# A change to a kernel

A Trainium2 kernel in raw Bass. Each change is traced through the code before it is run; then its result is given, and at the end why.

## The inputs

From the reference program:

~~~python
kernel_name = 'mk_conv_preact_d4_conv_nchw16_0a193b'
~~~

The reference program's inputs, by name, type and shape:

~~~text
x: float32 [8, 16, 128, 128]
L0_conv_w_attn: float32 [144, 48]
L0_conv_w_attn_proj: float32 [48, 48]
L0_conv_w_fc: float32 [192, 48]
L0_conv_w_fc_proj: float32 [48, 192]
L0_conv_conv_w: float32 [16, 48]
L0_conv_conv_b: float32 [16]
L1_conv_Wc: float32 [16, 16]
L1_conv_bc: float32 [16]
L1_conv_W1: float32 [16, 16]
L1_conv_b1: float32 [16]
L1_conv_W2: float32 [16, 16]
L1_conv_b2: float32 [16]
L1_conv_W3: float32 [16, 16]
L1_conv_b3: float32 [16]
L1_conv_W4: float32 [16, 16]
L1_conv_b4: float32 [16]
L2_conv_A: float32 [16, 16, 9, 6]
L2_conv_Bc: float32 [16, 16, 9, 4]
L3_conv_base_weight: float32 [16, 16, 9, 9]
L3_conv_spline_weight: float32 [16, 16, 9, 9, 8]
L3_conv_spline_scaler: float32 [16, 16, 9, 9]
L3_conv_bias_weight: float32 [16]
~~~

## The kernel

This version passes the check below. Parts that the changes do not touch are left out, as marked.

~~~python
import concourse.bass as bass
from concourse import mybir
from contextlib import ExitStack
F32 = mybir.dt.float32
BF16 = mybir.dt.bfloat16
I32 = mybir.dt.int32
ALU = mybir.AluOpType
ACT = mybir.ActivationFunctionType
AX = mybir.AxisListType
P = 128
NB, C, H, W = 8, 16, 128, 128
HW = H * W
GN_EPS = 1e-5
PW = W + 1
# ... lines 15 to 18 left out
SUP = NSUB * SUB
# ... lines 20 to 27 left out
DEG = 5
CG = 4
# ... lines 30 to 36 left out
        self.engine, self.sem, self.n = engine, sem, 0
# ... lines 38 to 41 left out
class Norm:
    CHUNKS = 32
    def __init__(self, nc, ctx, tag):
        def sb(name, shape):
            return ctx.enter_context(nc.sbuf_tensor(f"{tag}_{name}", shape, F32))
# ... lines 47 to 96 left out
EMB = 3 * C
SETS = 2
# ... lines 99 to 110 left out
T_WIDTHS = (3, 3, 2, 2)
C_GROUPS = {"conv": (2, "out"), "mlp": (6, "mlp"), "proj": (6, "attn")}
class Plan:
# ... lines 114 to 122 left out
    def ring(self, groups):
# ... lines 124 to 132 left out
        at, n = {"first": 0}, sizes[-1] if self.first else 0
        for name, (size, of) in groups.items():
# ... lines 135 to 150 left out
def norm0(nc, x, pair, g0):
    ROWS = 32
    with ExitStack() as ctx:
        def sb(name, shape, dt=F32):
            return ctx.enter_context(nc.sbuf_tensor(name, shape, dt))
        def sem(name):
            return ctx.enter_context(nc.semaphore(name))
# ... lines 158 to 162 left out
        with nc.Block() as block:
            @block.sync
            def _(sp):
                for k in range(8):
                    sp.dma_start(X[:, k * HW // 8:(k + 1) * HW // 8], x[:, k * HW // 8:(k + 1) * HW // 8]).then_inc(x_in[k], 16)
                norm.sync_part(sp, pair)
                for k in range(H // ROWS):
                    sp.wait_ge(ready, 3 * (k + 1))
                    sp.dma_start(g0[:, k * ROWS:(k + 1) * ROWS, :], G[:, k * ROWS:(k + 1) * ROWS, :]).then_inc(stored, 16)
                sp.wait_ge(stored, H // ROWS * 16)
            @block.vector
            def _(dve):
                v = nc.vector
                link = Chain(dve, chain)
                norm.vector_part(dve, link, lambda k, n: X[:, k * n:(k + 1) * n],
                                 lambda e, k: e.wait_ge(x_in[k // 4], 16))
                x3 = X[:].rearrange("p (h w) -> p h w", w=W)
                for k in range(H // ROWS):
                    r = slice(k * ROWS, (k + 1) * ROWS)
                    for to, of in ((slice(1, W + 1), slice(0, W)), (slice(0, 1), slice(W - 1, W)), (slice(W + 1, W + 2), slice(0, 1))):
                        v.tensor_scalar(G[:, r, to], x3[:, r, of], norm.rstd[:], norm.shift[:], ALU.mult, ALU.add).then_inc(ready, 1)
            @block.tensor
            def _(pe):
                norm.tensor_part(pe)
            @block.scalar
            def _(act):
                norm.scalar_part(act)
def layer0(nc, io, g0, x1):
    with ExitStack() as ctx:
        def sb(name, shape, dt=F32):
            return ctx.enter_context(nc.sbuf_tensor(name, shape, dt))
        def ps(name, shape):
            return ctx.enter_context(nc.psum_tensor(name, shape, F32))
        def sem(name):
            return ctx.enter_context(nc.semaphore(name))
# ... lines 198 to 206 left out
        TB = sb("a_tb", [P, F2, W + 2])
# ... lines 208 to 243 left out
        with nc.Block() as block:
# ... lines 245 to 248 left out
            def _(sp):
# ... lines 250 to 252 left out
                at = 0
# ... lines 254 to 256 left out
                for pair in range(NPAIR):
                    if pair:
                        sp.wait_ge(n1, pair * NCHUNK * 5)
                    for s in range(SETS):
                        rows = g0[(pair * SETS + s) * C:(pair * SETS + s + 1) * C]
                        for i in range(3):
                            to = TB[:, s * EMB + i * C:s * EMB + (i + 1) * C, :]
                            lo, hi = max(0, 1 - i), min(H, H + 1 - i)
                            sp.dma_start(to[lo:hi], rows[:, lo + i - 1:hi + i - 1, :].rearrange("c h w -> h c w")).then_inc(tb_in, 16)
                            if i != 1:
                                edge, of = (0, H - 1) if i == 0 else (H - 1, 0)
# ... lines 268 to 281 left out
            def _(pe):
# ... lines 283 to 380 left out
            def _(dve):
# ... lines 382 to 536 left out
            def _(pool):
                g_ = nc.gpsimd
                def body(p):
                    if not p.attn:
                        return
                    k = p.chunk
                    pool.wait_ge(q_read, k * TW + TW + 2)
                    pool.wait_ge(c_read, p.c_base + 2)
                    for d in (-2, 2):
                        query_key(g_, d).then_inc(sc_p, 1)
                    for d in range(3):
                        y = PR[:, 3 * d, :]
                        for e in (1, 2):
                            pool.wait_ge(val_v, k * 9 + 3 * d + e + 1 + 9)
                            if e == 2:
                                pool.wait_ge(val_p, k * 6 + 2 * d + 1)
                            g_.tensor_tensor(y, y, PR[:, 3 * d + e, :], ALU.add).then_inc(val_p, 1)
                steps(pool, body)
            @block.scalar
            def _(act):
                s_ = nc.scalar
# ... lines 558 to 567 left out
                def gelu(p, g):
                    kb = p.behind
                    act.wait_ge(c_made, p.c_base + (p.c_at["mlp"] + g - 1 if g >= 2 else 0))
                    for m in range(3):
                        n = g * 3 + m
                        act.wait_ge(f_made, kb * 18 + n + 1)
                        s_.activation(G[:, g % 2, m, :], fps[:, n % 2, :], ACT.Gelu).then_inc(f_read, 1)
                def square_tokens(k, parity):
                    act.wait_ge(n1, k * 5 + 3)
                    s_.activation(hA[:], Tc[:, parity], ACT.Square).then_inc(n1_sq, 1)
# ... lines 578 to 580 left out
                def read_qkv(k, ws):
                    for w in ws:
                        act.wait_ge(q_made, k * TW + w + 1)
                        s_.activation(QKV[:, w, :], qps[:, w % 2, 0:3 * F2], ACT.Copy).then_inc(q_read, 1)
                def read_tokens(p, name, g):
                    at, n = sum(T_WIDTHS[:g]), T_WIDTHS[g]
                    read_t(p, name, g, hAT[:, at:at + n, :], n)
                def square_residual(p, d):
                    act.wait_ge(c_read, p.c_base + p.c_at["proj"] + 2 * d + 2 + 2)
                    s_.activation(hB[:, d], x1c[:, d], ACT.Square).then_inc(n2_sq, 1)
                def square_out(p, d):
                    act.wait_ge(c_read, p.c_base + p.c_at["mlp"] + 6 + 2)
                    s_.activation(squares()[:, d * CW:(d + 1) * CW, :], x2c[:, d], ACT.Square).then_inc(n3_sq, 1)
                def body(p):
# ... lines 595 to 623 left out
                    if p.attn:
                        act.wait_ge(soft, k * 9 + 6)
                        s_.activation(At[:], At[:], ACT.Exp, scale=float(HEAD) ** -0.5).then_inc(soft_exp, 1)
# ... lines 627 to 649 left out
def layer1(nc, x1, x2, pw, pair, w1):
    TILE = 1024
    NT = HW // TILE
    LOADS = 8
    with ExitStack() as ctx:
        def sb(name, shape, dt=F32):
            return ctx.enter_context(nc.sbuf_tensor(name, shape, dt))
        def sem(name):
            return ctx.enter_context(nc.semaphore(name))
        X = sb("l1_x", [P, HW])
        with ExitStack() as ctx1:
            def sb1(name, shape, dt=F32):
                return ctx1.enter_context(nc.sbuf_tensor(name, shape, dt))
# ... lines 663 to 670 left out
            bias = sb1("l1_bias", [P, 2])
# ... lines 672 to 692 left out
            with nc.Block() as block:
                @block.sync
                def _(sp):
                    for k in range(LOADS):
                        n = HW // LOADS
                        sp.dma_start(X[:, k * n:(k + 1) * n], x1[:, k * n:(k + 1) * n]).then_inc(x_in[k], 16)
                    norm.sync_part(sp, pair)
                    sp.dma_start(mats[:], w1[0]).then_inc(w_in, 16)
                    sp.dma_start(vecs[:], w1[1]).then_inc(w_in, 16)
                    for k in range(4):
                        n = HW // 4
                        sp.wait_ge(out_done, (k + 1) * NT // 4)
                        sp.dma_start(x2[:, k * n:(k + 1) * n], X[:, k * n:(k + 1) * n]).then_inc(stored, 16)
                    sp.wait_ge(stored, 4 * 16)
                @block.vector
                def _(dve):
# ... lines 709 to 727 left out
                    v.tensor_scalar(G[:], X[:], norm.rstd[:], norm.shift[:], ALU.mult, ALU.add).then_inc(g_ready, 1)
                    with dve.Fori(0, NT // 2) as it:
                        for j in range(2):
                            at = it * (2 * TILE) + j * TILE
                            dve.wait_ge(gates_ready, it * 2 + j + 1)
                            v.scalar_tensor_tensor(gate[:, j, 0, :], gate[:, j, 0, :], 1.0, gate[:, j, 1, :],
                                                   ALU.add, ALU.add).then_inc(sum_done, 1)
                            dve.wait_ge(sum_done, it * 2 + j + 1)
                            v.tensor_tensor(mix[:, j, :], gate[:, j, 0, :], G[:, bass.ds(at, TILE)],
                                            ALU.mult).then_inc(mix_ready, 1)
                            dve.wait_ge(out_made, it * 2 + j + 1)
                            xt = X[:, bass.ds(at, TILE)]
                            v.scalar_tensor_tensor(xt, ops[:].rearrange("p a n -> p (a n)"), vecs[:, 4:5], xt,
                                                   ALU.add, ALU.add).then_inc(out_done, 1)
                @block.tensor
                def _(pe):
# ... lines 744 to 751 left out
                    with pe.Fori(0, NT // 2) as it:
                        for j in range(2):
                            at = it * (2 * TILE) + j * TILE
# ... lines 755 to 766 left out
                def _(act):
                    s = nc.scalar
                    act.sem_inc(tanh_done, 2)
                    norm.scalar_part(act)
                    act.wait_ge(g_ready, 1)
                    with act.Fori(0, NT // 2) as it:
                        for j in range(2):
                            act.wait_ge(mix_ready, it * 2 + j - 1 + 2)
                            for m in range(2):
                                act.wait_ge(pre_made, it * 4 + j * 2 + m + 1)
                                s.activation(gate[:, j, m, :], gps[:, m, :, :].rearrange("p a n -> p (a n)"),
                                             ACT.Tanh, bias=bias[:, m:m + 1]).then_inc(tanh_done, 1)
                            act.wait_ge(tanh_done, it * 4 + j * 2 + 2 + 2)
                            s.activation(gate[:, j, :, :], gate[:, j, :, :], ACT.Sigmoid).then_inc(gates_ready, 1)
        powers(nc, ctx, X, pw, pair)
def powers(nc, ctx, X, pw, pair):
# ... lines 783 to 786 left out
    with ExitStack() as ctx2:
        def sb(name, shape, dt=F32):
            return ctx2.enter_context(nc.sbuf_tensor(name, shape, dt))
        def sem(name):
            return ctx2.enter_context(nc.semaphore(name))
# ... lines 792 to 799 left out
        zeroed = sem("pw_zeroed")
# ... lines 801 to 807 left out
        with nc.Block() as block:
            @block.sync
            def _(sp):
                for u in range(BUF):
                    sp.sem_inc(stored[u], 16)
                norm.sync_part(sp, pair)
                lines = pw.rearrange("t c i (b n) -> t i b c n", b=NB)
                with sp.Fori(0, NCH // BUF) as it:
                    for u in range(BUF):
                        k = it * BUF + u
                        for part, (t, ready) in enumerate(((hi, hi_ready), (mid, mid_ready), (lo, lo_ready))):
                            sp.wait_ge(ready, k * DEG + DEG)
                            for i in range(DEG):
                                sp.dma_start(lines[part, i, :, :, bass.ds(k * CH, CH)], t[:, u, i, :]).then_inc(stored[u], 16)
                for u in range(BUF):
                    sp.wait_ge(stored[u], NCH // BUF * STORES * 16 + 16)
            @block.gpsimd
            def _(pool):
                nc.gpsimd.memset(GP[:], 0.0).then_inc(zeroed, 1)
            @block.vector
            def _(dve):
# ... lines 829 to 831 left out
                dve.wait_ge(zeroed, 1)
                v.tensor_scalar(image_rows(GP), X[:].rearrange("p (h w) -> p h w", w=W), norm.rstd[:], norm.shift[:],
                                ALU.mult, ALU.add).then_inc(padded, 1)
                dve.wait_ge(padded, 1)
                with dve.Fori(0, NCH // BUF) as it:
                  for u in range(BUF):
                    k = it * BUF + u
                    g = GP[:, bass.ds(k * CH, CH)]
                    of = [g] + [up[:, i, :] for i in range(DEG - 1)]
                    for i, (a, b) in enumerate(((0, 0), (1, 0), (1, 1), (3, 0))):
                        v.tensor_tensor(up[:, i, :], of[a], of[b], ALU.mult).then_inc(up_ready, 1)
                        dve.wait_ge(up_ready, k * (DEG - 1) + i + 1)
                    for i in range(DEG):
                        dve.wait_ge(hi_ready, k * DEG + i + 1)
                        v.tensor_tensor(rest[:, i, :], of[i], hi[:, u, i, :], ALU.subtract).then_inc(rest_ready, 1)
                    dve.wait_ge(stored[u], it * (STORES * 16) + 16)
                    for i in range(DEG):
                        dve.wait_ge(mid_ready, k * DEG + i + 1)
                        v.tensor_tensor(lo[:, u, i, :], rest[:, i, :], mid[:, u, i, :], ALU.subtract).then_inc(lo_ready, 1)
                    dve.wait_ge(lo_ready, k * DEG + DEG)
            @block.tensor
            def _(pe):
                norm.tensor_part(pe)
            @block.scalar
            def _(act):
                s = nc.scalar
                norm.scalar_part(act)
                act.wait_ge(padded, 1)
                with act.Fori(0, NCH // BUF) as it:
                  for u in range(BUF):
                    k = it * BUF + u
                    act.wait_ge(stored[u], it * (STORES * 16) + 16)
                    for i in range(DEG):
                        if i:
                            act.wait_ge(up_ready, k * (DEG - 1) + i)
                        src = up[:, i - 1, :] if i else GP[:, bass.ds(k * CH, CH)]
                        s.activation(hi[:, u, i, :], src, ACT.Copy).then_inc(hi_ready, 1)
                    for i in range(DEG):
                        act.wait_ge(rest_ready, k * DEG + i + 1)
                        s.activation(mid[:, u, i, :], rest[:, i, :], ACT.Copy).then_inc(mid_ready, 1)
NPP = len(AROUND) // 2
NPAIRED = NCG * NPP
# ... lines 874 to 877 left out
Q_BANKS, P_BANKS, A_RING, R_RING = 2, 3, 18, 9
# ... lines 879 to 893 left out
def layer2(nc, pw, l2w, out2):
# ... lines 895 to 898 left out
    with ExitStack() as ctx:
        def sb(name, shape, dt=F32):
            return ctx.enter_context(nc.sbuf_tensor(name, shape, dt))
        def sem(name):
            return ctx.enter_context(nc.semaphore(name))
        wst = sb("l2_wst", [KROWS, 2, wcols], BF16)
        with ExitStack() as ctx0:
# ... lines 906 to 911 left out
            with nc.Block() as block:
                @block.sync
                def _(sp):
                    for k in range(2):
                        sp.dma_start(raw[:, k, :], l2w[k]).then_inc(w_in, 16)
                    sp.dma_start(mask[:], l2w[2]).then_inc(w_in, 16)
                @block.vector
                def _(dve):
                    v = nc.vector
                    link = Chain(dve, wchain)
                    dve.wait_ge(w_in, 48)
                    for k in range(2):
                        link(v.tensor_copy(part[:], raw[:, k, :]))
                        link(v.tensor_scalar(total[:], part[:], mask[:, 0:1], None, ALU.mult))
                        for m in (1, 2):
                            link(v.tensor_tensor(raw[:, k, :], raw[:, k, :], part[:], ALU.subtract))
                            link(v.tensor_copy(part[:], raw[:, k, :]))
                            link(v.scalar_tensor_tensor(total[:], part[:], mask[:, m:m + 1], total[:], ALU.mult, ALU.add))
                        link(v.tensor_copy(wst[:, k, :], total[:]))
# ... lines 931 to 938 left out
        pps = ctx.enter_context(nc.psum_tensor("l2_pps", [P, P_BANKS, 512], F32))
# ... lines 940 to 952 left out
        o_made = sem("l2_o_made")
# ... lines 954 to 965 left out
        with nc.Block() as block:
            @block.sync
            def _(sp):
# ... lines 969 to 973 left out
                def load(g, u, made):
                    sp.wait_ge(p_made, made)
                    rows = 0
                    for x_part, times in ((0, 3), (1, 2), (2, 1)):
                        for r in range(times):
                            for cg in range(NCG):
                                src = pw[x_part, cg * CG:(cg + 1) * CG, :, bass.ds(g * SUP, SUP)].rearrange("c i n -> (c i) n")
                                sp.dma_start(mv[rows:rows + CG * DEG, u, cg, :], src).then_inc(mv_in[u], 16)
# ... lines 982 to 984 left out
                def store(n, bank):
                    sp.wait_ge(o_copied, n + 1 + 1)
                    for j in range(NSUB):
                        sp.dma_start(out2[:, bass.ds(n * SUP + j * SUB, SUB)], O[32 * j:32 * j + C, bank, :]).then_inc(stored[bank], 16)
                for g in range(SLOTS):
                    load_supertile(g, g)
                with sp.Fori(0, NSUP // BODY - 1) as it:
                    for u in range(BODY):
                        load_supertile(it * BODY + u + SLOTS, u)
                        store(it * BODY + u, (u + 1) % 2)
                for g in range(NSUP - BODY, NSUP + 1):
                    if g + SLOTS < NSUP:
                        load_supertile(g + SLOTS, g)
                    elif g + SLOTS == NSUP:
                        load(0, 0, (NSUP + 1) * NBLK * NSUB)
                    store(g, (g + 1) % 2)
# ... lines 1001 to 1003 left out
            def _(pool):
                g = nc.gpsimd
                g.memset(mv[:], 1.0).then_inc(cleared, 1)
                g.memset(S[:], 0.0).then_inc(cleared, 1)
                g.memset(O[:], 0.0).then_inc(cleared, 1)
                pool.wait_ge(cleared, 3)
                def step(it, s):
                    m = s - LAG_SQ
                    if m >= 0 and m % 2 == 0 and m % NBLK in sq_pool:
                        a = A[:, m % A_RING:m % A_RING + 2, :]
                        pool.wait_ge(root_done, it * STEPS + m + 2)
                        g.tensor_tensor(a, a, a, ALU.mult).then_inc(sq_p, 2)
                run_steps(pool, step)
            @block.tensor
            def _(pe):
                t = nc.tensor
                def product(k, s, out):
                    sub, n = divmod(s, NBLK)
# ... lines 1022 to 1025 left out
                    for cg in (2 * (n - NPAIRED), 2 * (n - NPAIRED) + 1):
                        at = NPAIRED * P + cg * P
                        last = t.matmul(out, wst[:, k, at:at + P], x[:, cg, cols],
                                        start=cg % 2 == 0, stop=cg % 2 == 1)
                    return last
                def shifted_sum(k, bank, slot):
# ... lines 1032 to 1041 left out
                    if k == len(AROUND) - 1:
                        last.then_inc(o_made, 1)
# ... lines 1044 to 1050 left out
                def step(it, s):
                    sub, n = divmod(s, NBLK)
# ... lines 1053 to 1059 left out
                    if m >= 0:
                        pe.wait_ge(mul_done, it * STEPS + m - P_BANKS + 1 + A_RING)
                        product(0, m, pps[:, m % P_BANKS, 0:SUB]).then_inc(p_made, 1)
# ... lines 1063 to 1065 left out
                    sub, n = divmod(m, NBLK)
                    u, j = divmod(sub, NSUB)
# ... lines 1068 to 1082 left out
                    k, odd = divmod(m % (NBLK * NSUB) - SHIFT_FROM, SHIFT_EVERY)
# ... lines 1084 to 1092 left out
            def _(dve):
                v = nc.vector
                dve.sem_inc(mul_done, A_RING)
                def step(it, s):
                    if s % NBLK in ABS_DVE:
                        dve.wait_ge(q_made, it * STEPS + s + 1)
                        dve.wait_ge(mul_done, it * STEPS + s + 1)
                        v.tensor_scalar(A[:, s % A_RING, :].bitcast(I32), qps[:, s % Q_BANKS, 0:SUB].bitcast(I32),
                                        0x7FFFFFFF, None, ALU.bitwise_and).then_inc(abs_v, 1)
                    m = s - LAG_SQ
                    if m >= 0 and m % 2 == 0 and m % NBLK in SQ_DVE:
                        a = A[:, m % A_RING:m % A_RING + 2, :]
                        dve.wait_ge(root_done, it * STEPS + m + 2)
                        v.tensor_tensor(a, a, a, ALU.mult).then_inc(sq_v, 2)
                    m = s - LAG_MUL
                    if m >= 0:
                        wait_square(dve, it, m)
                        dve.wait_ge(p_made, it * STEPS + m + 1 + LOADED)
                        dve.wait_ge(summed, it * STEPS + m + 1)
                        v.tensor_tensor(R[:, m % R_RING, :], pps[:, m % P_BANKS, 0:SUB], A[:, m % A_RING, :],
                                        ALU.mult).then_inc(mul_done, 1)
                run_steps(dve, step)
            @block.scalar
            def _(act):
                s_ = nc.scalar
                act.sem_inc(s_copied, 1)
                act.sem_inc(o_copied, 1)
                def copy_out(bank, n, done):
                    act.wait_ge(o_made, n + 1)
                    act.wait_ge(stored[bank], done + 16)
                    s_.activation(O[:, bank, :], ops[:, bank, 0:SUB], ACT.Copy).then_inc(o_copied, 1)
                act.wait_ge(cleared, 3)
                def step(it, s):
                    if s % NBLK in abs_act:
                        act.wait_ge(q_made, it * STEPS + s + 1)
                        act.wait_ge(mul_done, it * STEPS + s + 1)
                        s_.activation(A[:, s % A_RING, :], qps[:, s % Q_BANKS, 0:SUB], ACT.Abs).then_inc(abs_a, 1)
                    m = s - LAG_ROOT
                    if m >= 0 and m % 2 == 0:
# ... lines 1132 to 1134 left out
                        s_.activation(a, a, ACT.Abs_reciprocal_sqrt, bias=1.0).then_inc(root_done, 2)
# ... lines 1136 to 1138 left out
                    sub, n = divmod(m, NBLK)
                    u, j = divmod(sub, NSUB)
                    if n == NPAIRED - 1:
                        act.wait_ge(summed, it * STEPS + m + 1 + R_RING)
                        s_.activation(S[:, u % SLOTS, j * SUB:(j + 1) * SUB], sps[:, 0:SUB], ACT.Copy).then_inc(s_copied, 1)
                    if m % (NBLK * NSUB) == COPY_OUT:
                        copy_out((u + 1) % 2, it * BODY + u, (it * (BODY // 2) + u // 2) * (NSUB * 16))
                run_steps(act, step)
                copy_out(1, NSUP, NSUP // 2 * NSUB * 16)
SPLINE = 8
GRID_STEP = 2.0 / 5
QW = W + 2
CROWS = 4
CHN = CROWS * QW
NCK = (H + 2 + CROWS - 1) // CROWS
NOUT = H // CROWS
PARITY, QUAD = 2, NB // 2
# ... lines 1156 to 1161 stand in the diff
        def sb(name, shape, dt=F32):
            return ctx.enter_context(nc.sbuf_tensor(name, shape, dt))
        def sem(name):
            return ctx.enter_context(nc.semaphore(name))
        X = sb("l3_x", [P, HW])
        wsp = sb("l3_wsp", [P, 3, 64])
# ... lines 1168 to 1173 stand in the diff
            def sb1(name, shape, dt=F32):
                return ctx1.enter_context(nc.sbuf_tensor(name, shape, dt))
            PIECES = 8
            ROWS = H // PIECES
            norm = Norm(nc, ctx1, "n3")
            Y = sb1("l3_y", [P, 3, ROWS * PW])
            G = sb1("l3_g", [P, NCK * CROWS, QW])
            sw = sb1("l3_sw", [P, 9, 9, C])
            scaler = sb1("l3_scaler", [P, 9, 9, C])
            bw = sb1("l3_bw", [P, 9, 9, C])
            x_in = [sem(f"l3_x_in{k}") for k in range(PIECES)]
            w_in = sem("l3_w_in")
            added, chain = sem("l3_added"), sem("l3_chain")
            zeroed, g_ready, g_stored = sem("l3_zeroed"), sem("l3_g_ready"), sem("l3_g_stored")
            with nc.Block() as block:
                @block.sync
                def _(sp):
                    for k in range(PIECES):
# ... lines 1192 to 1195 left out
                        at = SUP + PW + k * ROWS * PW
                        rows = out2[:, SUP:].rearrange("c (b n) -> b c n", b=NB)[:, :, at - SUP:at - SUP + ROWS * PW]
                        sp.dma_start(Y[:, k % 3, :], rows).then_inc(x_in[k], 16)
                        if k == 1:
                            norm.sync_part(sp, pair)
                            for t, src in ((sw, l3w[0]), (scaler, l3w[1]), (bw, l3w[2]), (place, l3w[3]), (cbias, l3w[4]),
                                           (mask, l3w[5]), (pick, l3w[6])):
                                sp.dma_start(t[:], src).then_inc(w_in, 16)
                    for k in range(PIECES):
                        sp.wait_ge(g_ready, k + 1)
                        lo = k * ROWS // CROWS
                        hi = lo + ROWS // CROWS if k < PIECES - 1 else NCK
                        for j in range(QUAD):
                            to = g3[lo:hi, :, :, j, :].rearrange("k e c n -> (e c) k n")
                            src = G[32 * j:32 * j + 32, lo * CROWS:hi * CROWS, :].rearrange("p (k r) w -> p k (r w)", r=CROWS)
                            sp.dma_start(to, src).then_inc(g_stored, 16)
                    sp.wait_ge(g_stored, PIECES * QUAD * 16)
# ... lines 1213 to 1218 stand in the diff
                    g.memset(G[:, H + 1:, :], 0.0).then_inc(zeroed, 1)
                    g.memset(G[:, 1:H + 1, 0:1], 0.0).then_inc(zeroed, 1)
                    g.memset(G[:, 1:H + 1, W + 1:], 0.0).then_inc(zeroed, 1)
                @block.vector
                def _(dve):
                    v = nc.vector
                    link = Chain(dve, chain)
                    def piece_in(e, k):
                        p, part = divmod(k, norm.CHUNKS // PIECES)
                        if part:
                            return
                        e.wait_ge(x_in[p], 32)
                        n = HW // PIECES
                        xk = X[:, p * n:(p + 1) * n].rearrange("p (h w) -> p h w", w=W)
                        yk = Y[:, p % 3, :].rearrange("p (h w) -> p h w", w=PW)[:, :, 1:1 + W]
                        v.tensor_tensor(xk, xk, yk, ALU.add).then_inc(added, 1)
# ... lines 1235 to 1241 stand in the diff
                                v.tensor_scalar(wsp[:, :, C * dy:C * dy + C], scaler[:, 0, 3 * dy:3 * dy + 3, :], 1.0 / 6, None, ALU.mult)
                            link(v.tensor_reduce(sw[:, 0, :, :], bw[:].rearrange("p m n f -> p n f m"), AX.X, ALU.add))
                            for lo, both, dy in ((0, 0, 0), (64, 0, 1), (0, 1, 2)):
                                for b in range(QUAD):
                                    last = v.tensor_scalar(wba[lo:lo + 64, both, :, b, :], sw[lo:lo + 64, 0, 3 * dy:3 * dy + 3, :],
# ... lines 1247 to 1253 stand in the diff
                                        norm.rstd[:], norm.shift[:], ALU.mult, ALU.add).then_inc(g_ready, 1)
                @block.tensor
                def _(pe):
                    norm.tensor_part(pe)
                @block.scalar
                def _(act):
                    norm.scalar_part(act)
        gx = sb("l3_gx", [P, GX, UNIT])
        gs = sb("l3_gs", [P, HALF, CHN])
        S = sb("l3_s", [P, PSLOTS, HALF, CHN])
        na = sb("l3_na", [P, 2, UNIT])
        a2 = sb("l3_a2", [P, 2, UNIT])
        b2 = sb("l3_b2", [P, UNIT])
        B = sb("l3_bases", [P, PARITY, QUAD, BSLOTS * CHN])
        planes = sb("l3_planes", [P, QUAD, PSLOTS * CROWS, W])
        pps = ctx.enter_context(nc.psum_tensor("l3_pps", [P, PBANKS, 512], F32))
        ops = ctx.enter_context(nc.psum_tensor("l3_ops", [P, 2, 512], F32))
        gx_in = [sem(f"l3_gx_in{k}") for k in range(GX)]
        gs_in = sem("l3_gs_in")
        v_done, silu_done = sem("l3_v_done"), sem("l3_silu_done")
# ... lines 1274 to 1280 stand in the diff
        with nc.Block() as block:
            @block.sync
            def _(sp):
                def store(k):
                    sp.wait_ge(o_done, k + 1)
                    sp.dma_start(outv[:, k * 512:(k + 1) * 512], X[:, k * 512:(k + 1) * 512]).then_inc(stored, 16)
                for n in range(NUNIT):
                    k, e = divmod(n, PARITY)
                    if n >= GX:
# ... lines 1290 to 1296 stand in the diff
                            rows = g3[k].rearrange("e c j n -> j (e c) n")[2 * h:2 * h + 2]
                            sp.dma_start(gs[0:64, h, :], rows).then_inc(gs_in, 16)
                            sp.dma_start(gs[64:P, h, 0:CHN - QW], rows[:, :, QW:]).then_inc(gs_in, 16)
# ... lines 1300 to 1310 stand in the diff
                def distance(n):
# ... lines 1312 to 1392 stand in the diff
                def pieces(k, dy):
                    row = k % PSLOTS * CROWS + dy
                    ring = PSLOTS * CROWS
                    if row >= ring:
                        return [(0, CROWS, row - ring)]
# ... lines 1398 to 1410 stand in the diff
                                last = t.matmul(pps[64 * e:64 * e + 64, m % PBANKS, :].rearrange("p (r w) -> p r w", w=W), wsp[:, dx, :],
                                                x, start=dx == 0, stop=dx == 2, skip_group_check=True)
                        last.then_inc(plane_made, 1)
                def gather(k):
                    bank = ops[:, k % 2, :]
                    rows_out = bank.rearrange("p (r w) -> p r w", w=W)
                    if k >= 2:
                        pe.wait_ge(o_done, k - 1)
                    pe.wait_ge(silu_done, k + 2)
                    silu = S[:].rearrange("p k h (r w) -> p k h r w", w=QW)
                    for both, dy in ((0, 0), (1, 2)):
                        for to, n, row in pieces(k, dy):
                            slots = [(to, n, row)]
                            if row % CROWS + n > CROWS:
                                cut = CROWS - row % CROWS
                                slots = [(to, cut, row), (to + cut, n - cut, row + cut)]
                            for to_, n_, row_ in slots:
                                slot, r = divmod(row_, CROWS)
                                for dx in range(3):
                                    for h in range(HALF):
                                        t.matmul(rows_out[64 * h:64 * h + 64, to_:to_ + n_, :],
# ... lines 1432 to 1448 stand in the diff
        return nc.dram_tensor(name, shape, dt, kind="Internal").ap()
    x1 = dram("x1", (P, HW))
    x2 = dram("x2", (P, HW))
    pw = dram("pw", (3, C, DEG, LINE), BF16)
    out2 = dram("out2", (C, SUP + LINE))
    g3 = dram("g3", (NCK, PARITY, C, QUAD, CHN))
    x = io["x"].rearrange("b c h w -> (b c) (h w)")
    if 0 in stages:
        g0 = dram("g0", (P, H, W + 2))
        norm0(nc, x, io["pair"], g0)
        layer0(nc, io, g0, x1)
    if 1 in stages:
# ... lines 1461 to 1463 left out
    if 3 in stages:
        layer3(nc, x2, out2, io["pair"],
               (io["w3_spline"], io["w3_scaler"], io["w3_base"], io["w3_place"], io["w3_bias"], io["w3_mask"], io["w3_pick"]),
               g3, io["out"])
def lay_out(inputs):
    import numpy as np
    def diagonal(m, times):
        rows, cols = m.shape
        full = np.zeros((times * rows, times * cols), m.dtype)
        for k in range(times):
            full[k * rows:(k + 1) * rows, k * cols:(k + 1) * cols] = m
# ... lines 1475 to 1499 left out
    got["w1_vecs"] = np.ascontiguousarray(np.stack([np.tile(a["L1_conv_" + n], NB) for n in ("bc", "b1", "b2", "b3", "b4")], axis=1))
    for name, src in (("w2_p", a["L2_conv_A"]), ("w2_q", a["L2_conv_Bc"])):
# ... lines 1502 to 1507 left out
        for cg in range(NCG):
            for c in range(CG):
                w = full[:, cg * CG + c]
                for j in range(len(X_PARTS)):
                    rows = slice(j * CG * DEG + c * DEG, j * CG * DEG + (c + 1) * DEG)
                    for k, p in enumerate(AROUND):
                        paired[rows, cg, k // 2, c, k % 2, :] = w[:, p, 1:].T
                    centre[rows, cg, (cg % 2) * CG + c, :] = w[:, CENTER, 1:].T
# ... lines 1516 to 1537 left out
    got["w3_mask"] = np.tile(np.repeat(np.eye(QUAD, dtype=f32), C, axis=0), (2, 1))
    planes = np.zeros((2, 4, C, 3, 2, C), f32)
    for dy in range(3):
        for e in range(2):
            planes[e, dy, :, dy, e, :] = np.eye(C)
    got["w3_pick"] = planes.reshape(P, 3, 32)
# ... lines 1544 to 1546 left out
def kernel(**inputs):
# ... lines 1548 to 1553 left out
    io["out"] = nc.dram_tensor("out_x", (NB, C, H, W), F32, kind="ExternalOutput").ap()
# ... lines 1555 to 1557 left out
~~~

## The check

Each version is built for the chip and then run in the instruction-level simulator with its race detector on. The run must end, and the outputs must be finite and agree with the reference within bounds. A version can fail by a data race, a semaphore race, a deadlock, NaN or inf, wrong values, a read of memory that it has not written, or a refusal by the build. The simulator fills memory that was never written with NaN and refuses most reads of bytes that still belong to an earlier tile.

## Change 1, to the kernel above

~~~diff
--- before.py
+++ after.py
@@ -1156,6 +1156,7 @@
 UNIT = QUAD * CHN
 GX, BSLOTS, PSLOTS, PBANKS = 3, 2, 3, 6
 HALF = 2
+KEEP_DVE = {3}
 assert QUAD * 32 == P and NCK == NOUT + 1
 def layer3(nc, x2, out2, pair, l3w, g3, out):
     with ExitStack() as ctx:
@@ -1168,6 +1169,7 @@
         wba = sb("l3_wba", [P, 2, 3, QUAD, C])
         pick = sb("l3_pick", [P, 3, 32])
         place = sb("l3_place", [P, 1])
+        two = sb("l3_two", [P, 1])
         cbias = sb("l3_cbias", [P, 1])
         mask = sb("l3_mask", [P, QUAD])
         with ExitStack() as ctx1:
@@ -1213,6 +1215,7 @@
                 @block.gpsimd
                 def _(pool):
                     g = nc.gpsimd
+                    g.memset(two[:], 2.0).then_inc(zeroed, 1)
                     g.memset(wsp[:], 0.0).then_inc(zeroed, 1)
                     g.memset(wba[:], 0.0).then_inc(zeroed, 1)
                     g.memset(G[:, 0, :], 0.0).then_inc(zeroed, 1)
@@ -1235,7 +1238,7 @@
                         e.wait_ge(added, p + 1)
                         if p == 3:
                             e.wait_ge(w_in, 7 * 16)
-                            e.wait_ge(zeroed, 2)
+                            e.wait_ge(zeroed, 3)
                             link(v.tensor_tensor(sw[:], sw[:], scaler[:], ALU.mult))
                             link(v.tensor_reduce(scaler[:, 0, :, :], sw[:].rearrange("p m n f -> p n f m"), AX.X, ALU.add))
                             for dy in range(3):
@@ -1247,7 +1250,7 @@
                                                            mask[lo:lo + 64, b:b + 1], None, ALU.mult)
                             link(last)
                     norm.vector_part(dve, link, lambda k, n: X[:, k * n:(k + 1) * n], piece_in)
-                    dve.wait_ge(zeroed, 6)
+                    dve.wait_ge(zeroed, 7)
                     x3 = X[:].rearrange("p (h w) -> p h w", w=W)
                     for k in range(PIECES):
                         v.tensor_scalar(G[:, 1 + k * ROWS:1 + (k + 1) * ROWS, 1:1 + W], x3[:, k * ROWS:(k + 1) * ROWS, :],
@@ -1274,7 +1277,7 @@
         na_done, nb_done = sem("l3_na_done"), sem("l3_nb_done")
         a2_done, b2_done = sem("l3_a2_done"), sem("l3_b2_done")
         a3_done, b3_done, bases = sem("l3_a3_done"), sem("l3_b3_done"), sem("l3_bases_ready")
-        plane_made, plane_kept = sem("l3_plane_made"), sem("l3_plane_kept")
+        plane_made, plane_kept, plane_kept_v = sem("l3_plane_made"), sem("l3_plane_kept"), sem("l3_plane_kept_v")
         o_made, o_done, stored = sem("l3_o_made"), sem("l3_o_done"), sem("l3_o_stored")
         NUNIT = NCK * PARITY
         outv = out.rearrange("b c h w -> (b c) (h w)")
@@ -1290,7 +1293,7 @@
                         sp.wait_ge(bases, n - GX + 1)
                     src = g3[k, e].rearrange("c j n -> c (j n)").unsqueeze(0).broadcast_to([SPLINE, C, UNIT])
                     sp.dma_start(gx[:, n % GX, :], src).then_inc(gx_in[n % GX], 16)
-                    if e == 0:
+                    if e == 1:
                         if k:
                             sp.wait_ge(silu_done, k)
                         for h in range(HALF):
@@ -1300,11 +1303,23 @@
                             if k + 1 < NCK:
                                 below = g3[k + 1].rearrange("e c j n -> j (e c) n")[2 * h:2 * h + 2, :, 0:QW]
                                 sp.dma_start(gs[64:P, h, CHN - QW:], below).then_inc(gs_in, 16)
-                    elif k >= 4:
-                        store(k - 4)
-                for k in range(NCK - 4, NOUT):
+                    elif k >= 6:
+                        store(k - 6)
+                for k in range(NCK - 6, NOUT):
                     store(k)
                 sp.wait_ge(stored, NOUT * 16)
+            def silu_after(n):
+                return (n - 3) // PARITY if n >= 3 and n % PARITY else None
+            def kept_after(n):
+                return ((n - 3) // PARITY, (0, 1) if n % PARITY else (2, 3)) if n >= 3 else (None, ())
+            def finished_after(n):
+                return (n - 8) // PARITY if n >= 8 and n % PARITY == 0 and (n - 8) // PARITY < NOUT else None
+            def keep(e, copy, k, j):
+                e.wait_ge(plane_made, k * QUAD + j + 1)
+                if k >= PSLOTS:
+                    e.wait_ge(o_made, k - PSLOTS + 1)
+                at = k % PSLOTS * CROWS
+                return copy(planes[:, j, at:at + CROWS, :], pps[:, (k * QUAD + j) % PBANKS, :].rearrange("p (r w) -> p r w", w=W))
             @block.scalar
             def _(act):
                 s_ = nc.scalar
@@ -1312,81 +1327,72 @@
                     x = gx[:, n % GX, :]
                     act.wait_ge(gx_in[n % GX], (n // GX + 1) * 16)
                     s_.activation(x, x, ACT.Abs, bias=place[:], scale=1.0 / GRID_STEP).then_inc(v_done, 1)
+                    act.wait_ge(v_done, n + 1)
+                    if n >= 2:
+                        act.wait_ge(a3_done, n - 1)
+                    s_.activation(na[:, n % 2, :], x, ACT.Relu, bias=two[:], scale=-1.0).then_inc(na_done, 1)
                 def silu(k):
                     pieces = (k + 1) * 6 if k + 1 < NCK else k * 6 + 4
                     act.wait_ge(gs_in, pieces * 16)
                     if k >= PSLOTS:
                         act.wait_ge(o_made, k - PSLOTS + 1)
                     s_.activation(S[:, k % PSLOTS, :, :], gs[:], ACT.Silu).then_inc(silu_done, 1)
-                def keep(k, j):
-                    act.wait_ge(plane_made, k * QUAD + j + 1)
-                    if k >= PSLOTS:
-                        act.wait_ge(o_made, k - PSLOTS + 1)
-                    at = k % PSLOTS * CROWS
-                    s_.activation(planes[:, j, at:at + CROWS, :], pps[:, (k * QUAD + j) % PBANKS, :].rearrange("p (r w) -> p r w", w=W),
-                                  ACT.Copy).then_inc(plane_kept, 1)
                 distance(0)
-                for n in range(NUNIT):
-                    k, e = divmod(n, PARITY)
+                for n in range(NUNIT + 3):
                     if n + 1 < NUNIT:
                         distance(n + 1)
-                    if n >= 2:
-                        act.wait_ge(bases, n - 1)
-                    act.wait_ge(na_done, n + 1)
-                    s_.activation(a2[:, n % 2, :], na[:, n % 2, :], ACT.Square).then_inc(a2_done, 1)
-                    act.wait_ge(nb_done, n + 1)
-                    if n:
-                        act.wait_ge(b3_done, n)
-                    s_.activation(b2[:], gx[:, n % GX, :], ACT.Square, scale=2.0).then_inc(b2_done, 1)
-                    if n >= 3:
-                        for j in (0, 1) if e else (2, 3):
-                            keep((n - 3) // PARITY, j)
-                    if e == 1:
+                    if n < NUNIT:
+                        if n >= 2:
+                            act.wait_ge(bases, n - 1)
+                        act.wait_ge(na_done, n + 1)
+                        s_.activation(a2[:, n % 2, :], na[:, n % 2, :], ACT.Square).then_inc(a2_done, 1)
+                        act.wait_ge(nb_done, n + 1)
+                        if n:
+                            act.wait_ge(b3_done, n)
+                        s_.activation(b2[:], gx[:, n % GX, :], ACT.Square, scale=2.0).then_inc(b2_done, 1)
+                    k, js = kept_after(n)
+                    for j in js:
+                        if j not in KEEP_DVE:
+                            keep(act, lambda to, of: s_.activation(to, of, ACT.Copy), k, j).then_inc(plane_kept, 1)
+                    k = silu_after(n)
+                    if k is not None:
                         silu(k)
-                for n in range(NUNIT, NUNIT + 3):
-                    for j in (0, 1) if n % PARITY else (2, 3):
-                        keep((n - 3) // PARITY, j)
             @block.vector
             def _(dve):
                 v = nc.vector
-                def slopes(n):
+                def slope(n):
                     x = gx[:, n % GX, :]
-                    dve.wait_ge(v_done, n + 1)
-                    if n >= 2:
-                        dve.wait_ge(a3_done, n - 1)
-                    v.tensor_scalar(na[:, n % 2, :], x, 2.0, 0.0, ALU.subtract, ALU.min).then_inc(na_done, 1)
                     dve.wait_ge(na_done, n + 1)
                     v.tensor_scalar(x, x, 1.0, 0.0, ALU.subtract, ALU.min).then_inc(nb_done, 1)
                 def finish(k):
                     x = X[:, k * 512:(k + 1) * 512]
                     dve.wait_ge(o_made, k + 1)
                     v.scalar_tensor_tensor(x, ops[:, k % 2, :], cbias[:], x, ALU.add, ALU.add).then_inc(o_done, 1)
-                slopes(0)
-                for n in range(NUNIT):
-                    k, e = divmod(n, PARITY)
+                slope(0)
+                for n in range(NUNIT + 7):
                     if n + 1 < NUNIT:
-                        slopes(n + 1)
-                    dve.wait_ge(a2_done, n + 1)
-                    v.tensor_tensor(a2[:, n % 2, :], a2[:, n % 2, :], na[:, n % 2, :], ALU.mult).then_inc(a3_done, 1)
-                    dve.wait_ge(b2_done, n + 1)
-                    dve.wait_ge(nb_done, n + 1)
-                    v.tensor_tensor(gx[:, n % GX, :], b2[:], gx[:, n % GX, :], ALU.mult).then_inc(b3_done, 1)
-                    if e == 1 and k >= 3:
-                        finish(k - 3)
-                for k in range(NCK - 3, NOUT):
-                    finish(k)
-            @block.gpsimd
-            def _(pool):
-                g_ = nc.gpsimd
-                for n in range(NUNIT):
-                    k, e = divmod(n, PARITY)
-                    pool.wait_ge(a3_done, n + 1)
-                    pool.wait_ge(b3_done, n + 1)
-                    if e == 0 and k >= BSLOTS:
-                        pool.wait_ge(plane_made, (k - BSLOTS + 1) * QUAD)
-                    at = k % BSLOTS * CHN
-                    g_.tensor_tensor(B[:, e, :, at:at + CHN], gx[:, n % GX, :].rearrange("p (j n) -> p j n", j=QUAD),
-                                     a2[:, n % 2, :].rearrange("p (j n) -> p j n", j=QUAD), ALU.subtract).then_inc(bases, 1)
+                        slope(n + 1)
+                    if n < NUNIT:
+                        k, e = divmod(n, PARITY)
+                        at = k % BSLOTS * CHN
+                        dve.wait_ge(a2_done, n + 1)
+                        v.tensor_tensor(a2[:, n % 2, :], a2[:, n % 2, :], na[:, n % 2, :], ALU.mult).then_inc(a3_done, 1)
+                        dve.wait_ge(b2_done, n + 1)
+                        dve.wait_ge(nb_done, n + 1)
+                        v.tensor_tensor(gx[:, n % GX, :], b2[:], gx[:, n % GX, :], ALU.mult).then_inc(b3_done, 1)
+                        dve.wait_ge(a3_done, n + 1)
+                        dve.wait_ge(b3_done, n + 1)
+                        if e == 0 and k >= BSLOTS:
+                            dve.wait_ge(plane_made, (k - BSLOTS + 1) * QUAD)
+                        v.tensor_tensor(B[:, e, :, at:at + CHN], gx[:, n % GX, :].rearrange("p (j n) -> p j n", j=QUAD),
+                                        a2[:, n % 2, :].rearrange("p (j n) -> p j n", j=QUAD), ALU.add).then_inc(bases, 1)
+                    k, js = kept_after(n) if n < NUNIT + 3 else (None, ())
+                    for j in js:
+                        if j in KEEP_DVE:
+                            keep(dve, v.tensor_copy, k, j).then_inc(plane_kept_v, 1)
+                    k = finished_after(n)
+                    if k is not None:
+                        finish(k)
             @block.tensor
             def _(pe):
                 t = nc.tensor
@@ -1398,13 +1404,18 @@
                     if row + CROWS <= ring:
                         return [(0, CROWS, row)]
                     return [(0, ring - row, row), (ring - row, row + CROWS - ring, 0)]
+                def wait_kept(m):
+                    k, j = divmod(m, QUAD)
+                    pe.wait_ge(plane_kept, k * (QUAD - len(KEEP_DVE)) + sum(i not in KEEP_DVE for i in range(j + 1)))
+                    if k or j >= min(KEEP_DVE):
+                        pe.wait_ge(plane_kept_v, k * len(KEEP_DVE) + sum(i in KEEP_DVE for i in range(j + 1)))
                 def multiply(k):
                     pe.wait_ge(bases, PARITY * (k + 1))
                     at = k % BSLOTS * CHN
                     for j in range(QUAD):
                         m = k * QUAD + j
                         if m >= PBANKS:
-                            pe.wait_ge(plane_kept, m - PBANKS + 1)
+                            wait_kept(m - PBANKS)
                         for dx in range(3):
                             for e in range(PARITY):
                                 x = B[:, e, j, at:at + CHN].rearrange("p (r w) -> p r w", w=QW)[:, :, dx:dx + W]
@@ -1432,17 +1443,18 @@
                                                  wba[:, both, dx, :, :].rearrange("p b f -> p (b f)"),
                                                  silu[:, slot, h, r:r + n_, dx:dx + W], start=both == 0 and dx == 0, stop=False,
                                                  skip_group_check=True)
-                    pe.wait_ge(plane_kept, (k + 2) * QUAD)
+                    wait_kept((k + 2) * QUAD - 1)
                     for dy in range(3):
                         for to, n, row in pieces(k, dy):
                             for j in range(QUAD):
                                 last = t.matmul(rows_out[32 * j:32 * j + 32, to:to + n, :], pick[:, dy, :],
                                                 planes[:, j, row:row + n, :], start=False, stop=dy == 2, skip_group_check=True)
                     last.then_inc(o_made, 1)
-                multiply(0)
-                for k in range(NOUT):
-                    multiply(k + 1)
-                    gather(k)
+                for k in range(NCK):
+                    multiply(k)
+                    if k >= 2:
+                        gather(k - 2)
+                gather(NOUT - 1)
 def build(nc, io, stages=(0, 1, 2, 3)):
     nc.disable_value_cache = True
     def dram(name, shape, dt=F32):
~~~

### Trace

1. Hunks in order.
 - Constant `KEEP_DVE = {3}`.
 - New SBUF tile `two` [P,1].
 - Pool memset of `two`, incrementing `zeroed`. The waits on `zeroed` go from 2 to 3 and from 6 to 7.
 - New semaphore `plane_kept_v`.
 - SP: the `gs` load moves from `e == 0` to `e == 1`. Stores lag by 6 instead of 4.
 - New helpers `silu_after`, `kept_after`, `finished_after`, `keep`.
 - Scalar: `distance` now also writes `na` by Relu. The loop runs to NUNIT+3, and `silu` moves to `silu_after(n)`.
 - Vector: `slope` only makes nb. Vector writes `B` by add and keeps plane j=3, and `finish` is rescheduled. The gpsimd block is removed.
 - PE: `wait_kept`; gather(k-2) follows multiply(k).

2. Constants: H=128 gives NCK = 133//4 = 33, NOUT = 32, NUNIT = 66. QW=130, CHN=520, UNIT=2080, GX=3, PBANKS=6, PSLOTS=3.

3. Does `two` fit? The second-block tiles in bytes per partition are:
 - X 65536, gx 24960, gs 4160, S 12480
 - na 16640, a2 16640, b2 8320
 - B 33280, planes 24576
 - wsp 768, wba 1536, pick 384

 These add to 209280. The four small tiles place, two, cbias and mask add 28, or 128 if each is padded to 32 bytes, giving at most 209408. The Trainium skill gives about 208 KiB usable, 212992 bytes, so about 3.5 KB remains. It fits.

4. Is `two` written before it is read? `g.memset(two[:], 2.0).then_inc(zeroed, 1)` is now the first memset. The memsets number two, wsp, wba and four on G, which is 7. Vector waits for 3 before using wsp and wba, which are memsets 2 and 3, and for 7 before the G writes. Scalar reads `two` only in the second Block, after Vector in the first has passed `zeroed` 7. The tile lives in `ctx`, not `ctx1`, so its bytes are not reused. Closed.

5. Is the arithmetic the same? Before: na = min(x-2,0), a3 = na³ ≤ 0, B = b3 - a3. Now: na = Relu(-x+2) = -min(x-2,0), a3 is the negated old value, and B = b3 + a3. The two are equal. ScalarE computes func(scale*in+bias), and a [P,1] bias is a legal operand. Closed.

6. First trips of `na` and `gx`.
 - `distance(n)` waits `gx_in`, does Abs in place, then waits `v_done` n+1, which orders Scalar's own write before its read.
 - It waits `a3_done` n-1 before overwriting na slot n%2. The a3 multiply of unit n-2 is that slot's last reader, and it itself follows `a2_done`, so the Square has read the slot too.
 - Vector's in-place nb waits `na_done` n+1, so it comes after the Relu read.
 - b2's Square waits `nb_done`, and the b3 multiply waits `b2_done`.
 - The B add waits `a3_done` and `b3_done`, both its own engine's writes, since Vector same-engine reads after writes need a wait or an explicit drain.
 - SP reloads gx after `bases` n-2, the last reader. No race in these trips.

7. Helper indices.
 - `silu_after`: n=3→0, 5→1, 65→31, 67→32. The Scalar loop ends at n=68, so all 33 are covered.
 - `kept_after`: n=3→(0,(0,1)), n=4→(0,(2,3)), n=68→(32,(2,3)).
 - `finished_after`: n=8→0, n=70→31. The Vector loop ends at 72, and n=72 gives 32, which is rejected.
 - Stores: k=6..32 gives 0..26, and the tail gives 27..31. The coverage is complete.

8. Can SP and Scalar advance together now that `gs` sits at e==1 and silu two units later? SP program order for the first units:
 - n=0: gx load 0.
 - n=1 (k=0, e=1): gx load 1, no silu wait, gs load 0.
 - n=2: gx load 2; k=1 < 6, so no store.
 - n=3 (k=1, e=1): wait `bases` ≥ 1, gx load 3, then `if k: sp.wait_ge(silu_done, k)`, that is `silu_done` ≥ 1.
 - n=4: gx load 4, only after that wait.

9. Who raises `silu_done` to 1? Only `silu`, through `.then_inc(silu_done, 1)`. `silu(0)` is called when `silu_after(n)` is 0, at Scalar iteration n=3. That iteration opens with `if n + 1 < NUNIT: distance(n + 1)`, so `distance(4)` runs first. It executes `act.wait_ge(gx_in[n % GX], (n // GX + 1) * 16)`, that is `gx_in[1]` ≥ 32. Only unit 1 has been loaded into slot 1, so the semaphore stands at 16. The second 16 comes from gx load 4, which SP issues after its wait on `silu_done` ≥ 1. This is a cycle: SP waits for silu(0), Scalar waits for gx load 4.

10. Could an initial increment on `silu_done` or another issuer break the cycle? The printed Scalar and SP bodies hold no `sem_inc` on it. `gather` waits `silu_done` ≥ k+2 for S of rows k and k+1, which matches a count without a preset. The gx loads are issued by SP only. The old order escaped: silu(k-1) ran at iteration 2k-1, whose distance call was 2k, and SP issued gx load 2k before its wait in the same trip. Now silu(k-1) runs at iteration 2k+1 behind distance(2k+2), while SP waits having issued only load 2k+1. The cycle stands.

11. Where do the other engines stop?
 - Vector: iteration 2 runs slope(3), since Scalar's distance(3) is done in its iteration 2, and B for unit 2 brings `bases` to 3. Iteration 3 needs slope(4) and `na_done` ≥ 5, but `na_done` is 4. Stuck.
 - PE: multiply(0) passes with `bases` 2. multiply(1) needs 4 and has 3. Stuck.
 - None of these feeds the cycle from outside.

12. Does anything fail earlier? Up to the stop, multiply(0) writes banks 0..3 only and has no predecessor in this Block. No keep, gather or finish has run: the first keep on Scalar is at n=3, behind distance(4), and on Vector at n=4. Collisions between keeps and matmuls therefore do not arise yet.

13. Remaining places, briefly. `wait_kept(m)` for m=0: kept ≥ 1, no v wait. For m=3: kept ≥ 3, kept_v ≥ 1. For m=4: kept ≥ 4, kept_v ≥ 1. These counts match three Scalar keeps and one Vector keep per k. In gather, `wait_kept((k+2)*QUAD-1)` gives 3(k+2) and k+2, which is correct. multiply(k) before gather(k-2) adds no wait that reaches back to SP's stop. These close but are never exercised past the first unit.

14. Weighing: arithmetic, space, counts and early orderings close. The moved `gs` wait closes a cycle with Scalar's prefetching `distance(4)` at k=1, on every schedule, before any output store. The forecast is that the run stops with SP, Scalar, Vector and PE all waiting.

Verdict before the run: it deadlocks (chance of passing: 2 in 100).

### Result

The version deadlocked.

~~~text
DeadlockException: Deadlock detected!
simulate(): machine quiescent with 43 timeline(s) still parked — deadlock:
  core 0 I-40955: parked on SemWait { wait: SyncWait { sync_type: semaphore, id: 239, ant_name: Some("l3_silu_done"), wait_mode: sem_ge_imm, wait_value: Some(1), wait_reg: None }, receive_overhead_ns: 0 }
  core 0 I-41401: parked on SemWait { wait: SyncWait { sync_type: semaphore, id: 235, ant_name: Some("l3_gx_in1"), wait_mode: sem_ge_imm, wait_value: Some(32), wait_reg: None }, receive_overhead_ns: 8 }
  core 0 I-42507: parked on SemWait { wait: SyncWait { sync_type: semaphore, id: 240, ant_name: Some("l3_na_done"), wait_mode: sem_ge_imm, wait_value: Some(5), wait_reg: None }, receive_overhead_ns: 7 }
  core 0 I-43353: parked on SemWait { wait: SyncWait { sync_type: semaphore, id: 246, ant_name: Some("l3_bases_ready"), wait_mode: sem_ge_imm, wait_value: Some(4), wait_reg: None }, receive_overhead_ns: 29 }
[cut]
~~~

## Trying a fix

Step 9 found it: the first parked wait is `l3_silu_done` at 1 (SP), the second `l3_gx_in1` at 32 (`distance(4)`). Waits at 5 and 4 follow; the rest is cut. A repair must let `silu` precede that prefetch; reordering inside one iteration keeps the new lags.

~~~diff
--- before.py
+++ after.py
@@ -1340,4 +1340,7 @@
                 distance(0)
                 for n in range(NUNIT + 3):
+                    k = silu_after(n)
+                    if k is not None:
+                        silu(k)
                     if n + 1 < NUNIT:
                         distance(n + 1)
@@ -1355,7 +1358,4 @@
                         if j not in KEEP_DVE:
                             keep(act, lambda to, of: s_.activation(to, of, ACT.Copy), k, j).then_inc(plane_kept, 1)
-                    k = silu_after(n)
-                    if k is not None:
-                        silu(k)
             @block.vector
             def _(dve):
~~~

At iteration 2k+1 Scalar now runs `silu(k-1)` before `distance(2k+2)`, so it needs only loads that SP issued by unit 2k-1, and SP's wait is met. The new risk is `silu(k)` waiting for `o_made` k-2: `gather(k-3)` needs keeps through iteration 2k, and `silu(k)` comes at 2k+3, so it closes. The last call, n=67, still gives 32. A race hidden behind the early stop remains the main doubt, though the printed counts close. Chance of passing: 88 in 100.

The patched version passed the check.

The pass confirms that no wait cycle remains in the simulator; the patched version was not run on a chip. The patch cures the fault and keeps the new lags, giving up the run of `distance(n + 1)` ahead of `silu`. The forecast's "needs only loads that SP issued by unit 2k-1" is false: `distance(2k+1)` precedes that `silu`, so gx load 2k+1 is needed, issued before SP's wait. "A repair must let `silu` precede that prefetch" is too strict: by the printed code, SP could instead issue gx load 2k+2 ahead of its wait for `silu_done` at k.

## Why change 1 failed

The rule is in the code: a queue stops at an unmet wait, so no cycle of waits may close. Before the change, the trip of SP that waited for `silu` had already issued the gx load that stood ahead of that `silu` in Scalar's queue. After it, that load comes in SP's next trip, behind the wait.

The same waits would hang a chip; the Trainium skill on debugging hangs names an unsatisfiable set of semaphore waits as a usual cause. Not run on a chip.

The trace in hindsight. The forecast of the trace was right. Steps 8 and 9 decided it, and step 11's values for Vector and PE hold too.

The result settles the doubt of step 10 about a preset on `silu_done`. The patched version keeps the sign change, `two`, `wait_kept` and the new `finish` schedule, so their closures agree with its pass. No second fault showed.

To carry over. When a load or its consumer moves to another trip of a software-pipelined loop, write out both queues for the first trips, including prefetch calls such as `distance(n + 1)`. Then check that each load that the consumer's queue waits for ahead of the consumer is issued before the loading queue waits on that consumer.
